# A change to a kernel

A Trainium2 kernel in raw Bass. Each change is traced through the code before it is run; then its result is given, and at the end why.

## The inputs

From the reference program:

~~~python
kernel_name = 'mk_decoder_postln_d1_seqx_r4_81aeb2'
~~~

The reference program's inputs, by name, type and shape:

~~~text
x: float32 [8, 112, 256]
ctx_1024: float32 [8, 375, 256]
mask_1x1xSxS2_ik0: int32 [1, 1, 112, 375]
L0_attn_w_qkv: float32 [256, 3072]
L0_attn_w_out: float32 [1024, 256]
L0_attn_b_out: float32 [256]
L0_xattn_Wq: float32 [256, 256]
L0_xattn_bq: float32 [256]
L0_xattn_Wk: float32 [256, 256]
L0_xattn_bk: float32 [256]
L0_xattn_Wv: float32 [256, 256]
L0_xattn_bv: float32 [256]
L0_xattn_Wo: float32 [256, 256]
L0_xattn_bo: float32 [256]
L0_ffn_up: float32 [8, 512, 256]
L0_ffn_gate: float32 [8, 512, 256]
L0_ffn_down: float32 [8, 256, 512]
L0_ffn_router: float32 [8, 256]
L0_ffn_w_up_s: float32 [512, 256]
L0_ffn_w_gate_s: float32 [512, 256]
L0_ffn_w_down_s: float32 [256, 512]
~~~

## The kernel

This version passes the check below. Parts that the changes do not touch are left out, as marked.

~~~python
from contextlib import ExitStack
import concourse.bass as bass
from concourse import mybir
dt = mybir.dt
F32, F32R, BF16, I32, U32 = dt.float32, dt.float32r, dt.bfloat16, dt.int32, dt.uint32
ALU = mybir.AluOpType
ACT = mybir.ActivationFunctionType
AX = mybir.AxisListType
B, S, C = 8, 112, 256
KC = C // 128
H = 16
D1 = 64
INNER = H * D1
G1 = 4
S2 = 375
KT = 3
SK = S2 // KT
D2 = C // H
# ... lines 19 to 26 left out
STRIPS = 4
GROUPS = H // STRIPS
SLOTS = B * GROUPS
RING = 2 * STRIPS
FEWEST_TILES = -(-T // TILE)
EXTRA_TILES = ROUTED_TILES - FEWEST_TILES
# ... lines 33 to 38 stand in the diff
    with ctx:
        def sb(name, shape, d=F32):
            return ctx.enter_context(nc.sbuf_tensor(name, shape, d))
        def sem(name):
# ... lines 43 to 49 stand in the diff
        minus_half = sb("minus_half", [128, 1])
        xres = sb("xres", [128, NT, C])
        x2T = sb("x2T", [128, KC, T])
        wx = sb("wx", [128, 4, KC, C])
        cols = sb("cols", [128, 2, KC])
# ... lines 55 to 61 left out
        xT = x2T[:, :, :].rearrange("p k n -> p (k n)").rearrange("p (i k n) -> p i k n", i=PAIRS, k=KC)
# ... lines 63 to 69 left out
        top = [0]
        def carve(n):
            top[0] += n
            assert top[0] <= ARENA
            return arena[:, top[0] - n:top[0]]
# ... lines 75 to 90 stand in the diff
        qz = sb("qz", [128, 2, KC, 2, 2, S])
        v2_all = sb("v2", [128, 2 * KT * H * VP])
        v2 = v2_all[0:SK, :].rearrange("p (b k h d) -> p b k h d", b=2, k=KT, h=H)
        qscale = sb("qscale", [128, 2, S_PAIR])
        parity = sb("parity", [128, 2])
        x1T = sb("x1T", [128, KC, T])
        p2_all = sb("p2", [128, RING * S2])
        p2 = [p2_all[0:S, j * S2:(j + 1) * S2] for j in range(RING)]
        pT_all = sb("pT2", [128, RING * KT * S])
        pT2 = pT_all[:, :].rearrange("p (r t n) -> p r t n", r=RING, t=KT)
        nm2 = sb("nm2", [S, H])
        oT2 = sb("oT2", [128, 4, S])
        o2 = sb("o2", [S, C])
        rc2 = sb("rc2", [S, H])
        on2T = x1T
        mask_i = sb("mask_i", [S, S2], I32)
        mask0 = sb("mask0", [S, S2])
        allm = sb("allm", [S, 1])
# ... lines 109 to 116 stand in the diff
        routerT = sb("routerT", [128, KC, E])
        upto = qscale[:, 0, 0:128]
        ones = sb("ones", [128, 128])
        used = qz[:, 0].rearrange("p m a j n -> p (m a j n)")
# ... lines 121 to 144 left out
        gr = p2_all[:, 2 * C:2 * C + HID]
        zr = p2_all[:, 0:C]
        shared_r = p2_all[:, 4 * C:5 * C + 1]
        fin = [p2_all[:, j * C:(j + 1) * C] for j in (6, 7)]
# ... lines 149 to 153 left out
        pause = sem("pause")
        consts = sem("consts")
        w_loaded = {n: sem(f"w_{n}") for n in ("out", "x", "small", "mask", "shared")}
        w_qk, w_v = sems("w_qk", 8), sems("w_v", 2)
        w_first, w_experts = sem("w_first"), sem("w_experts")
        xT_loaded = sems("xT_loaded", 2)
# ... lines 160 to 166 stand in the diff
        ot1 = sems("ot1", 2)
        wout1 = sem("wout1")
        xb1 = sem("xb1")
        y1, st1, ag1, ve1, rstd1, x1_done = (sem(n) for n in ("y1", "st1", "ag1", "ve1", "rstd1", "x1_done"))
        ctx_loaded = sems("ctx_loaded", 2)
        prep = sem("prep")
        q_any = sem("q_any")
        v2_ones = sem("v2_ones")
        xb2 = sem("xb2")
        x1t_pe, x1t_sb, q_pe, q_sb = (sem(n) for n in ("x1t_pe", "x1t_sb", "q_pe", "q_sb"))
        k_pe, k_sb, v_pe, v_sb = sem("k_pe"), sem("k_sb"), sem("v_pe"), sem("v_sb")
        scores2, max2, exp2, turn2 = sem("scores2"), sem("max2"), sem("exp2"), sem("turn2")
        pt2_act, pt2_dve = sem("pt2_act"), sem("pt2_dve")
        pv2 = sem("pv2")
        ot2 = sem("ot2")
        on_pe, rc_done, on_sb, ont_pe, ont_sb = (sem(n) for n in ("on_pe", "rc_done", "on_sb", "ont_pe", "ont_sb"))
        wo_pe = sem("wo_pe")
        y2, st2, ag2, ve2, rstd2, x2_done = (sem(n) for n in ("y2", "st2", "ag2", "ve2", "rstd2", "x2_done"))
        x2t_pe, x2t_sb = sem("x2t_pe"), sem("x2t_sb")
        lgt_sb = sem("lgt_sb")
        s_logit, s_route, s_incl, s_eload = sem("s_logit"), sem("s_route"), sem("s_incl"), sem("s_eload")
        sh_gu, sh_g, sh_h, sh_y, sh_ysb = (sem(n) for n in ("sh_gu", "sh_g", "sh_h", "sh_y", "sh_ysb"))
        scattered, tokens, shared_out = sem("scattered"), sem("tokens"), sem("shared_out")
        xs_loaded, shared_in = sem("xs_loaded"), sem("shared_in")
        xst_pe, xst_sb, gu_pe, g_sb, h_sb, ht_pe, ht_sb, yr_pe = (
# ... lines 192 to 203 stand in the diff
            return eng.value_load(extra_i[0:1, 0:1], min_val=0, max_val=EXTRA_TILES) + FEWEST_TILES
        def width(grp):
            return min(SH, T - grp * SH)
        block = ctx.enter_context(nc.Block())
        @block.sync
        def _(sp):
# ... lines 210 to 213 left out
            for c in range(2):
                sp.dma_start(wv1[:, c], a["wv1"][:, c]).then_inc(w_v[c], 16)
            sp.dma_start(xT[:, 1:], a["xT"][:, 1:]).then_inc(xT_loaded[1], 16)
            sp.dma_start(wout, a["wout"]).then_inc(w_loaded["out"], 16)
            sp.dma_start(xres[:], a["x"]).then_inc(w_loaded["x"], 16)
            for j, n in enumerate(("b_out", "bv", "bo")):
                sp.dma_start(rows[:, j, :], a[n].to_broadcast([128, C])).then_inc(w_loaded["small"], 16)
# ... lines 221 to 230 left out
            sp.wait_ge(consts, 3)
# ... lines 232 to 270 left out
        def _(g):
            g.memset(ident[:], 0.0).then_inc(consts, 1)
            g.memset(minus_half[:], -0.5).then_inc(consts, 1)
            g.memset(blank[:, 0:C], 0.0)
            g.iota(blank[:, C:C + 1], pattern=[[0, 1]], base=1 << 20, channel_multiplier=1,
                   allow_small_or_imprecise_dtypes=True).then_inc(consts, 1)
            g.wait_ge(consts, 3)
            g.affine_select(out=ident[:], in_=ident[:], compare_op=ALU.not_equal, fill=1.0, base=0,
# ... lines 279 to 284 stand in the diff
            g.wait_ge(consts, 5)
            g.iota(steps7[:], pattern=[[TILE, 7]], base=0, channel_multiplier=0,
                   allow_small_or_imprecise_dtypes=True).then_inc(consts, 1)
            g.iota(eidx[:], pattern=[[1, E]], base=0, channel_multiplier=0,
                   allow_small_or_imprecise_dtypes=True).then_inc(consts, 1)
            g.iota(tiles_i[:], pattern=[[1, ROUTED_TILES]], base=0, channel_multiplier=0,
                   allow_small_or_imprecise_dtypes=True).then_inc(consts, 1)
# ... lines 292 to 295 left out
            for t in range(NT):
                if t >= 2:
                    g.wait_ge(y1, t - 1)
# ... lines 299 to 304 left out
            def add_bo(t):
                g.wait_ge(x1_done, t + 1)
                if t < 2:
                    g.wait_ge(y1, NT)
# ... lines 309 to 319 left out
            g.affine_select(out=upto, in_=ones[:], compare_op=ALU.is_ge, fill=0.0, base=0,
                            pattern=[[1, 128]], channel_multiplier=-1).then_inc(consts, 1)
# ... lines 322 to 349 left out
        def _(pe):
            def project_qk(n):
# ... lines 352 to 357 left out
                elif n == 8:
                    pe.wait_ge(xT_loaded[1], 16)
                if n in (8, 9) or n >= 8 and u in (4, 5) or n >= 16 and u in (0, 1):
                    pe.wait_ge(v1_sb, 2 * (n // 4) - 2 + n % 2 + 1)
                elif n >= 2:
                    pe.wait_ge(qk_sb, n - 1)
                J = PE_J1[n % 2]
                for m in range(2):
                    if n == 0:
                        pe.wait_ge((w_first, w_qk[0])[m], 16)
                    for k in range(KC):
                        mm = pe.matmul(J[:, m * S_PAIR:(m + 1) * S_PAIR], wqk[:, 2 * u + m, k, :], xT[:, i, k, :],
                                       start=(k == 0), stop=(k == KC - 1))
# ... lines 371 to 386 stand in the diff
                for g in range(2):
                    if pair:
                        pe.wait_ge(exp1[g], b + 1)
# ... lines 390 to 424 stand in the diff
                pe.wait_ge(ot1[0], t + 2)
                if t == 0:
                    pe.wait_ge(w_loaded["out"], 16)
                    pe.wait_ge(prep, 7)
                else:
                    pe.wait_ge(y1, t)
                for k in range(8):
                    mm = pe.matmul(PE_W1[:, 0:C], oT1[:, k, t * TILE:(t + 1) * TILE], wout[:, k, :], start=(k == 0), stop=(k == 7))
                mm.then_inc(wout1, 1)
            def turn_x1(t, M=PE_M2):
                pe.wait_ge(x1_done, t + 1)
                for k in range(KC):
                    mm = pe.transpose(M[:, k * TILE:(k + 1) * TILE], xres[:, t, k * 128:(k + 1) * 128], ident[:])
# ... lines 438 to 457 left out
            def between1(b, c):
                J = PE_J1[c % 2]
                if b < B - 1 and c < 2:
                    project_v1(b + 1, c)
                elif b < B - 2:
                    project_qk(8 + 4 * b + c - 2)
                elif b == B - 2:
                    if c == 2:
                        pe.wait_ge(w_loaded["small"], 16 * 10)
                    if c < 4:
                        pe.wait_ge(v1_sb, 2 * B - 3 + c)
                        project_k(c - 2, 0, J)
                    else:
                        pe.wait_ge(k_sb, c - 3)
                        project_v(c - 4, 0, J)
                elif c < 2:
                    pe.wait_ge(v_sb, c + 1)
                    turn_x1(c, J)
                elif c == 2:
                    pe.wait_ge(x1t_sb, 1)
                    project_v(2, 0, J)
                elif c == 3:
                    project_q(0, J)
                elif c == 4:
                    pe.wait_ge(v_sb, KT)
                    project_k(0, 1, J)
                else:
                    pe.wait_ge(q_sb, 1)
                    project_k(1, 1, J)
            pe.wait_ge(consts, 3)
            for _ in range(WARM):
                pe.matmul(PE_M2[:, 0:C], blank[:, 0:128], blank[:, 0:C], start=True, stop=True)
            for n in range(8):
                project_qk(n)
            for c in range(2):
                project_v1(0, c)
            for b in range(B):
                score1(0, b)
                if b >= 2:
                    out1(b - 2)
                between1(b, 0)
                if b < 2:
                    between1(b, 1)
# ... lines 501 to 514 stand in the diff
                    pe.wait_ge(prep, 5)
                    pe.matmul(PE_W1[:, 0:S], anyw, ident[0:S, 0:S], start=True, stop=True).then_inc(q_any, 1)
            def score2(n):
                b, g = n // GROUPS, n % GROUPS
                lent_banks_back(n)
                if n == 0:
                    pe.wait_ge(exp1[2], B)
                    pe.wait_ge(exp1[3], B)
                    pe.wait_ge(k_sb, 2 * KC)
                else:
                    pe.wait_ge(max2, n * STRIPS)
# ... lines 526 to 528 left out
                m, par = g // 2, g % 2
                for r in range(STRIPS):
                    rows_r = slice(32 * r, 32 * r + 32)
                    mm = pe.matmul(PE_S2[r][0:S, 0:S2], qz[rows_r, b // 2 % 2, m, par, b % 2, :], kT2[rows_r, b % 2, m, :],
                                   start=True, stop=True)
                mm.then_inc(scores2, 1)
# ... lines 535 to 541 stand in the diff
                    pe.wait_ge(pt2_act, n * 3 - 2)
                elif r == 1:
                    pe.wait_ge(pt2_act, n * 3 - 1)
                elif n + 1 < SLOTS:
                    pe.wait_ge(max2, (n + 1) * STRIPS + r - 1)
                i = n * STRIPS + r
                for t in range(KT):
                    mm = pe.transpose(PE_T2[r][0:SK, t * S:(t + 1) * S], p2[i % RING][:, t * SK:(t + 1) * SK], ident[0:S, 0:S])
                mm.then_inc(turn2, 1)
            def value2(n):
# ... lines 552 to 554 left out
                if g == 0:
                    pe.wait_ge(v_sb, b * KT + KT)
                    if b == 0:
                        pe.wait_ge(ot1[0], B)
                    else:
                        pe.wait_ge(ot2, b)
                for t in range(KT):
                    for r in range(STRIPS):
                        mm = pe.matmul(PE_V2[VP * r:VP * r + VP, g * S:(g + 1) * S], v2[:, b % 2, t, g * STRIPS + r, :],
                                       pT2[0:SK, (n * STRIPS + r) % RING, t, :], start=(t == 0), stop=(t == KT - 1))
                mm.then_inc(pv2, 1)
            def turn_o(b, M=PE_M2):
                pe.wait_ge(ot2, b + 1)
                for n in range(4):
                    mm = pe.transpose(M[0:S, n * 128:(n + 1) * 128], oT2[:, n, :], ident[:])
                mm.then_inc(on_pe, 1)
            def turn_on(b, M=PE_M2):
                pe.wait_ge(on_sb, b + 1)
                for k in range(KC):
                    mm = pe.transpose(M[:, k * S:(k + 1) * S], o2[:, k * 128:(k + 1) * 128], ident[0:S, 0:S])
# ... lines 575 to 580 left out
            def turn_x2(t, M=PE_L2):
                pe.wait_ge(x2_done, t + 1)
                for k in range(KC):
                    mm = pe.transpose(M[:, k * TILE:(k + 1) * TILE], xres[:, t, k * 128:(k + 1) * 128], ident[:])
# ... lines 585 to 604 left out
            def between(n, place):
                b, g = n // GROUPS, n % GROUPS
                if place == 1:
                    pe.wait_ge(max2, n * STRIPS + 3)
# ... lines 609 to 612 left out
                if (g, place) == (0, 2) and 1 <= b < B - 1:
                    if b == 1:
                        pe.wait_ge(x1t_sb, NT)
                    elif b == 2:
# ... lines 617 to 628 left out
                if (g, place) == (2, 0) and b >= 1:
                    if b in (2, 4):
                        pe.wait_ge(q_sb, b // 2 + 2)
                    elif b + 1 < B:
# ... lines 633 to 714 left out
            logits_t(NT - 1, 1, bank[7])
            for t in range(NT):
                if t in (0, NT - 1):
                    pe.wait_ge(lgt_sb, 2 if t == 0 else 3)
                mm = pe.transpose(bank[6][:, t * E:(t + 1) * E], lgT[:, t * TILE:(t + 1) * TILE], ident[0:E, 0:E])
# ... lines 720 to 723 left out
            pe.matmul(bank[1][:, 0:NT * E], upto, onehot.rearrange("p b e -> p (b e)"), start=True, stop=True)
            pe.matmul(bank[1][:, NT * E:2 * NT * E], ones[:], onehot.rearrange("p b e -> p (b e)"),
# ... lines 726 to 734 left out
            XB, GB, UB, HB, YB = bank[0], bank[2], bank[4], bank[1], bank[6]
            def head_tile(t, first):
# ... lines 737 to 739 left out
                for k in range(KC):
                    mm = pe.transpose(XB[:, k * 128:(k + 1) * 128], xs[:, k * 128:(k + 1) * 128], ident[:])
# ... lines 742 to 753 left out
            def turn_h(t, first):
# ... lines 755 to 757 left out
                for m in range(HT):
                    mm = pe.transpose(HB[:, m * 128:(m + 1) * 128], hr[:, m * 128:(m + 1) * 128], ident[:])
# ... lines 760 to 801 left out
            down(tiles - 1, d, False)
        @block.scalar
        def _(act):
            def evac_v(c, b):
# ... lines 806 to 825 stand in the diff
            def evac_x1(t, M=PE_M2):
                act.wait_ge(x1t_pe, t + 1)
                act.activation(x1T[:, :, t * TILE:(t + 1) * TILE], M[:, 0:KC * TILE].rearrange("p (k n) -> p k n", k=KC),
                               ACT.Copy).then_inc(x1t_sb, 1)
            def evac_on(b):
                act.wait_ge(ont_pe, b + 1)
                act.activation(on2T[:, :, b * S:(b + 1) * S], PE_M2[:, 0:KC * S].rearrange("p (k n) -> p k n", k=KC),
                               ACT.Copy).then_inc(ont_sb, 1)
            def evac_x2(t, M=PE_L2):
                act.wait_ge(x2t_pe, t + 1)
                act.activation(x2T[:, :, t * TILE:(t + 1) * TILE], M[:, 0:KC * TILE].rearrange("p (k n) -> p k n", k=KC),
                               ACT.Copy).then_inc(x2t_sb, 1)
            act.dma_start(xT[:, 0], a["xT"][:, 0]).then_inc(xT_loaded[0], 16)
            for c in range(2):
                evac_v(c, 0)
            for b in range(B):
                exps(0, b)
                exps(1, b)
                if b < B - 1:
                    evac_v(0, b + 1)
                else:
                    evac_x1(0, PE_J1[0])
                exps(2, b)
                if b < B - 1:
                    evac_v(1, b + 1)
                else:
                    evac_x1(1, PE_J1[1])
                exps(3, b)
                if b == B - 2:
                    for m in range(KC):
                        evac_k(m, 0, PE_J1[m])
                evac_o(0, b)
                if b == B - 1:
                    evac_k(0, 1, PE_J1[0])
                    evac_k(1, 1, PE_J1[1])
                evac_o(1, b)
            def exps2(n, r):
                i = n * STRIPS + r
                act.wait_ge(max2, i + 1)
                act.activation(p2[i % RING], p2[i % RING], ACT.Exp, bias=nm2[:, i % H:i % H + 1], scale=-1.0).then_inc(exp2, 1)
            def evac_pt(n, r):
                i = n * STRIPS + r
                act.wait_ge(turn2, i + 1)
                if n >= 2:
                    act.wait_ge(pv2, n - 1)
                act.activation(pT2[0:SK, i % RING], PE_T2[r][0:SK, 0:KT * S].rearrange("p (k n) -> p k n", k=KT),
                               ACT.Copy).then_inc(pt2_act, 1)
# ... lines 873 to 892 left out
            for n in range(SLOTS):
                before_exps(n)
                if n >= 1:
                    evac_pt(n - 1, 0)
                exps2(n, 0)
                if n >= 1:
                    evac_pt(n - 1, 1)
                exps2(n, 1)
                between(n, 0)
                if n >= 1:
                    evac_pt(n - 1, 2)
# ... lines 904 to 906 left out
            evac_pt(SLOTS - 1, 0)
            evac_pt(SLOTS - 1, 1)
            evac_x2(NT - 2)
            evac_pt(SLOTS - 1, 2)
            def evac_logits(n, t0, t1, bk):
                act.wait_ge(s_logit, n)
                act.activation(lgT[:, t0 * TILE:t1 * TILE], bk[0:E, 0:(t1 - t0) * TILE], ACT.Copy).then_inc(lgt_sb, 1)
            def shared_silu(n):
# ... lines 915 to 917 left out
                act.activation(gs[:, 0:width(n // HT)], bank[2 + 2 * (n % 2)][:, 0:width(n // HT)], ACT.Silu).then_inc(sh_g, 1)
            evac_logits(1, 0, 4, bank[0])
            evac_on(B - 1)
            evac_logits(2, 4, NT - 1, bank[1])
# ... lines 922 to 925 left out
            def tile_silu(t, first):
# ... lines 927 to 929 left out
                act.activation(gr[:], bank[2][:], ACT.Silu).then_inc(g_sb, 1)
            def evac_h(t, first):
# ... lines 932 to 934 left out
                act.activation(hrT, bank[1][:].rearrange("p (k n) -> p k n", k=HT), ACT.Copy).then_inc(ht_sb, 1)
# ... lines 936 to 944 left out
        def _(v):
            def evac_qk(n):
                i, u = n // 8, n % 8
                v.wait_ge(qk_pe, n + 1)
                if i >= 2:
                    v.wait_ge(scores1[3], 2 * i - 2)
                dst = (qT if u < 4 else kT)[i % 2][:, 2 * (u % 4):2 * (u % 4) + 2, :]
                v.tensor_scalar(dst, PE_J1[n % 2][:, 0:2 * S_PAIR].rearrange("p (k n) -> p k n", k=2),
                                D1 ** -0.5 if u < 4 else 1.0, None, ALU.mult).then_inc(qk_sb, 1)
            def rowmax(g, b):
# ... lines 955 to 973 stand in the diff
                v.tensor_tensor(ybuf[:, p], src, xb[:, p], ALU.add).then_inc(sy, 1)
                v.wait_ge(sy, b + 1)
                v.bn_stats(stats[:, p], ybuf[:, p]).then_inc(ss, 1)
                v.wait_ge(ss, b + 1)
# ... lines 978 to 981 left out
            def ln1_a(t):
                layernorm_a(PE_W1[:, 0:C], wout1, xb1, t, t % 2, y1, st1, ag1, ve1)
            def ln1_b(t):
                p = t % 2
                v.wait_ge(rstd1, t + 1)
                v.tensor_scalar(xres[:, t], ybuf[:, p], mv[:, p, 0:1], rstd[:, p:p + 1], ALU.subtract, ALU.mult).then_inc(x1_done, 1)
            def mask_bias():
                v.wait_ge(w_loaded["mask"], 16)
                v.tensor_scalar(mask0[:], mask_i[:], 0.0, None, ALU.is_equal).then_inc(prep, 1)
                v.wait_ge(prep, 1)
                v.tensor_reduce(allm[:], mask0[:], AX.X, ALU.min).then_inc(prep, 1)
                v.wait_ge(prep, 2)
                v.tensor_scalar(anym[:], allm[:], -1.0, 1.0, ALU.mult, ALU.add).then_inc(prep, 1)
                v.wait_ge(prep, 3)
                v.wait_ge(consts, 5)
                v.tensor_scalar(anyw, ones[0:S, :], anym[:], None, ALU.mult).then_inc(prep, 1)
                v.tensor_scalar(bias[:], mask0[:], anym[:], MASKED, ALU.mult, ALU.mult).then_inc(prep, 1)
            def query_scale():
                v.wait_ge(q_any, 1)
                v.wait_ge(consts, 4)
                v.tensor_reduce(parity[:], ident[:].rearrange("p (a two d) -> p two a d", two=2, d=D2), AX.XY, ALU.add).then_inc(prep, 1)
                v.wait_ge(prep, 6)
                for par in range(2):
                    last = v.tensor_scalar(qscale[:, par].rearrange("p (j n) -> p j n", j=2),
                                           PE_W1[:, 0:S].unsqueeze(1).to_broadcast([128, 2, S]),
                                           parity[:, par:par + 1], -D2 ** -0.5, ALU.mult, ALU.mult)
                last.then_inc(prep, 1)
            def evac_q(i, M=PE_M2):
                v.wait_ge(q_pe, i + 1)
                if i == 0:
                    v.wait_ge(prep, 7)
                if i >= 2:
                    v.wait_ge(scores2, (2 * i - 2) * GROUPS)
                for m in range(KC):
                    last = v.scalar_tensor_tensor(out=qz[:, i % 2, m].rearrange("p a j n -> p a (j n)"),
                                                  in0=M[:, m * S_PAIR:(m + 1) * S_PAIR].unsqueeze(1).to_broadcast([128, 2, S_PAIR]),
                                                  scalar=cols[:, 0, m:m + 1], in1=qscale[:], op0=ALU.add, op1=ALU.mult)
                last.then_inc(q_sb, 1)
            def evac_v(t, b, M=PE_M2):
                v.wait_ge(v_pe, b * KT + (t + 1))
                v.tensor_tensor(v2[:, b % 2, t, :, 0:D2], M[0:SK, 0:C].rearrange("p (h d) -> p h d", h=H),
# ... lines 1023 to 1065 stand in the diff
                    query_scale()
            def mask_and_max(n, r):
                i = n * STRIPS + r
                v.wait_ge(scores2, n + 1)
                if i >= RING:
                    v.wait_ge(turn2, i - RING + 1)
                v.sem_inc(pause, 1)
                v.tensor_tensor_reduce(p2[i % RING], PE_S2[r][0:S, 0:S2], bias[:], 1.0, 3e38, ALU.add, ALU.min,
                                       accum_out=nm2[:, i % H:i % H + 1]).then_inc(max2, 1)
            def evac_pt2(n):
                i = n * STRIPS + STRIPS - 1
# ... lines 1077 to 1079 left out
                v.tensor_copy(pT2[0:SK, i % RING], PE_T2[STRIPS - 1][0:SK, 0:KT * S].rearrange("p (k n) -> p k n", k=KT)).then_inc(pt2_dve, 1)
# ... lines 1081 to 1085 left out
            def normalise2(b, M=PE_M2):
                o = M[0:S, :].rearrange("p (h d) -> p h d", h=H)
                v.wait_ge(on_pe, b + 1)
                v.reciprocal(rc2[:].unsqueeze(2), o[:, :, D2:D2 + 1]).then_inc(rc_done, 1)
                v.wait_ge(rc_done, b + 1)
                v.tensor_tensor(o2[:].rearrange("p (h d) -> p h d", h=H), o[:, :, 0:D2],
                                rc2[:].unsqueeze(2).to_broadcast([S, H, D2]), ALU.mult).then_inc(on_sb, 1)
            def ln2_a(t):
                layernorm_a(PE_M2[:, 0:C], wo_pe, xb2, t, t % 2, y2, st2, ag2, ve2)
            def ln2_b(t):
                p = t % 2
                v.wait_ge(rstd2, t + 1)
                v.tensor_scalar(xres[:, t], ybuf[:, p], mv[:, p, 0:1], rstd[:, p:p + 1], ALU.subtract, ALU.mult).then_inc(x2_done, 1)
            def between(n, place):
# ... lines 1100 to 1106 left out
                if (g, place) == (0, 3) and b >= 1:
                    evac_v(2, b, PE_L2)
                if (g, place) == (1, 0) and b >= 3:
                    ln2_b(b - 3)
                if (g, place) == (1, 4) and b in (2, 4):
                    evac_q(b // 2 + 1)
                if (g, place) == (2, 2) and b == 0:
                    evac_q(1)
# ... lines 1115 to 1118 left out
                if (g, place) == (2, 3) and b + 1 < B:
                    evac_v(0, b + 1, PE_L2)
                if (g, place) == (3, 3) and b + 1 < B:
                    evac_v(1, b + 1, PE_L2)
# ... lines 1123 to 1141 left out
            def shared_product(k):
                v.wait_ge(sh_g, k + 1)
                v.wait_ge(sh_gu, 2 * k + 2)
                v.tensor_tensor(hTs[:, k % HT, 0:width(k // HT)], gs[:, 0:width(k // HT)], bank[3 + 2 * (k % 2)][:, 0:width(k // HT)], ALU.mult).then_inc(sh_h, 1)
# ... lines 1146 to 1151 left out
            v.tensor_copy(lgT[:, (NT - 1) * TILE:T], bank[7][0:E, 0:TILE]).then_inc(lgt_sb, 1)
            shared_product(0)
            v.wait_ge(s_logit, 4)
            chain(v.tensor_copy(logit, bank[6][:, 0:NT * E].rearrange("p (b e) -> p b e", b=NT)))
# ... lines 1156 to 1161 left out
            v.wait_ge(consts, 9)
            chain(v.tensor_tensor(onehot, eidx[:].unsqueeze(1).to_broadcast([128, NT, E]),
                                  tidx[:, :, 0:1].to_broadcast([128, NT, E]), ALU.is_equal))
# ... lines 1165 to 1167 left out
            chain(v.tensor_copy(incl, bank[1][:, 0:NT * E].rearrange("p (b e) -> p b e", b=NT)))
            v.memset(cnt[:, 0, :], 0.0)
            chain(v.memset(ends[:, 0:1], 0.0))
            for b in range(NT):
                chain(v.tensor_tensor(cnt[:, b + 1, :], bank[1][:, (NT + b) * E:(NT + b + 1) * E], cnt[:, b, :], ALU.add))
            shared_product(2)
            chain(v.tensor_tensor(fills, steps7[:].unsqueeze(1).to_broadcast([128, E, 7]),
                                  cnt[:, NT, :].unsqueeze(2).to_broadcast([128, E, 7]), ALU.is_lt))
# ... lines 1176 to 1185 left out
            chain(v.scalar_tensor_tensor(out=incl, in0=ends[:, 0:E].unsqueeze(1).to_broadcast([128, NT, E]), scalar=float(TILE),
                                         in1=pos, op0=ALU.mult, op1=ALU.add))
            chain(v.tensor_tensor(pos, incl, onehot, ALU.mult))
# ... lines 1189 to 1191 left out
            chain(v.tensor_tensor(past, tiles_i[:].unsqueeze(2).to_broadcast([1, ROUTED_TILES, E - 1]),
                                  ends[0:1, 1:E].unsqueeze(1).to_broadcast([1, ROUTED_TILES, E - 1]), ALU.is_ge))
            chain(v.tensor_reduce(expertf[:], past, AX.X, ALU.add))
            chain(v.tensor_copy(expert[:], expertf[:]))
            chain(v.tensor_tensor(taken[:], tiles_i[:, FEWEST_TILES:], ends[0:1, E:E + 1].to_broadcast([1, EXTRA_TILES]), ALU.is_lt))
# ... lines 1197 to 1199 left out
            def shared_sum(b):
                v.wait_ge(sh_y, b + 1)
                v.tensor_tensor(ysh[:, b, 0:C], bank[6 + b % 2][:, 0:C], xres[:, b], ALU.add).then_inc(sh_ysb, 1)
# ... lines 1203 to 1209 left out
            def evac_x(t, first):
# ... lines 1211 to 1213 left out
                v.tensor_copy(xsT, bank[0][:, 0:KC * 128].rearrange("p (k n) -> p k n", k=KC)).then_inc(xst_sb, 1)
            def product(t, first):
# ... lines 1216 to 1219 left out
                v.tensor_tensor(hr[:], gr[:], bank[4][:], ALU.mult).then_inc(h_sb, 1)
            def finish(t, first, p=0):
# ... lines 1222 to 1225 left out
                v.tensor_tensor(zr, bank[6][:, 0:C], shared_r[:, 0:C], ALU.add).then_inc(sum3, 1)
# ... lines 1227 to 1237 left out
                v.tensor_scalar(fin[p], zr, mv3[:, 0:1], rs3[:, p:p + 1], ALU.subtract, ALU.mult).then_inc(done3, 1)
# ... lines 1239 to 1255 left out
def kernel(**inputs):
    import numpy as np
    import concourse.bacc as bacc
    from concourse.bass_utils import run_bass_kernel_spmd
    g = {k: np.asarray(v) for k, v in inputs.items()}
    def tiles(w):
        return np.ascontiguousarray(w.reshape(-1, 128, w.shape[1]).transpose(1, 0, 2))
    def split(w, n):
        return np.ascontiguousarray(w.reshape(KC, 128, n, -1).transpose(1, 2, 0, 3))
    def per_batch(x):
        return np.ascontiguousarray(x.transpose(0, 2, 1).reshape(B, KC, 128, -1).transpose(0, 2, 1, 3))
# ... lines 1267 to 1272 stand in the diff
    arrays = {
        "xT": split(g["x"].reshape(T, C).T, PAIRS),
        "x": np.ascontiguousarray(g["x"].reshape(NT, TILE, C).transpose(1, 0, 2)),
# ... lines 1276 to 1282 stand in the diff
        "bo": g["L0_xattn_bo"].reshape(1, C),
        "bq": np.ascontiguousarray(g["L0_xattn_bq"].reshape(KC, 128).T),
        "bk": np.ascontiguousarray(g["L0_xattn_bk"].reshape(KC, 128).T),
        "router": tiles(g["L0_ffn_router"].T),
# ... lines 1287 to 1290 left out
        "ug": np.stack([tiles(np.concatenate([a, b]).T) for a, b in zip(gates, ups)]),
        "dn": np.stack([tiles(d.T) for d in downs]),
# ... lines 1293 to 1299 left out
~~~

## The check

Each version is built for the chip and then run in the instruction-level simulator with its race detector on. The run must end, and the outputs must be finite and agree with the reference within bounds. A version can fail by a data race, a semaphore race, a deadlock, NaN or inf, wrong values, a read of memory that it has not written, or a refusal by the build. The simulator fills memory that was never written with NaN and refuses most reads of bytes that still belong to an earlier tile. The race detector takes semaphore waits and drains, with what follows from them, as order. Queue order serves between TensorE's matmuls and transposes, except in the row-tile case below; on another engine it does not order a compute instruction's write after an earlier compute instruction's read, whatever the distance. It also counts as data races, when nothing orders them, two engines on one PSUM bank and 32-partition quadrant, reads included; two matmuls from different row tiles of one tiling mode into one bank and quadrant; and two Pool instructions in which different Q7 cores both read or both write the same 16 partitions, the cores being counted from each operand's start partition. A wait on an engine's compute instruction covers its earlier compute instructions. Most reads of SBUF or PSUM bytes last written under another tensor's name are refused, padding included.

## Change 1, to the kernel above

~~~diff
--- before.py
+++ after.py
@@ -33,6 +33,8 @@
 PAIRS = B // 2
 NT = T // TILE
 S_PAIR = 2 * S
+SQ = 32
+QB = -(-S // SQ)
 WARM = 3
 def build(nc, a, out):
     ctx = ExitStack()
@@ -43,7 +45,8 @@
             return ctx.enter_context(nc.semaphore(name))
         def sems(name, n):
             return [sem(f"{name}_{j}") for j in range(n)]
-        bank = [ctx.enter_context(nc.psum_tensor(f"bank{j}", [128, 512], F32)) for j in range(8)]
+        banks = ctx.enter_context(nc.psum_tensor("banks", [128, 8 * 512], F32))
+        bank = [banks[:, j * 512:(j + 1) * 512] for j in range(8)]
         slots_x = nc.dram_tensor("slots_x", (ROUTED_TILES * TILE, C), F32, kind="Internal").ap()
         slots_s = nc.dram_tensor("slots_s", (ROUTED_TILES * TILE, C + 1), F32, kind="Internal").ap()
         ident = sb("ident", [128, 128])
@@ -75,16 +78,16 @@
         wqk = carve(KC * 2 * INNER).rearrange("p (u k n) -> p u k n", u=16, k=KC)
         wv1 = carve(KC * INNER).rearrange("p (c k n) -> p c k n", c=2, k=KC)
         wout = carve(INNER // 128 * C).rearrange("p (k n) -> p k n", n=C)
-        v1 = [carve(INNER)[0:S] for _ in range(2)]
+        v1 = [carve(INNER).rearrange("p (j n) -> p j n", j=QB) for _ in range(2)]
         qT = [carve(8 * S_PAIR).rearrange("p (k n) -> p k n", k=8) for _ in range(2)]
         kT = [carve(8 * S_PAIR).rearrange("p (k n) -> p k n", k=8) for _ in range(2)]
         oT1 = carve(8 * T).rearrange("p (k n) -> p k n", k=8)
         by_expert = arena[:, :].rearrange("p (e n) -> p e n", e=E)
         ug = by_expert[:, :, 0:UG].rearrange("p e (k n) -> p e k n", k=KC)
         dn = by_expert[:, :, UG:UG + DN].rearrange("p e (k n) -> p e k n", k=HT)
-        nm1 = sb("nm1", [S, H])
-        rs1 = sb("rs1", [S, H])
-        rc1 = sb("rc1", [S, H])
+        nm1 = sb("nm1", [128, H])
+        rs1 = sb("rs1", [128, H])
+        rc1 = sb("rc1", [128, H])
         mid = sb("mid", [128, 1, 2 * KC * S2])
         ctxT = mid[:, 0, :].rearrange("p (b k n) -> p b k n", b=2, k=KC)
         kT2 = sb("kT2", [128, 2, KC, S2])
@@ -109,8 +112,9 @@
         anym = sb("anym", [S, 1])
         anyw = oT2[0:S, :, :].rearrange("p k n -> p (k n)")[:, 0:128]
         bias = mask0
-        p1 = [p2_all[0:S, j * G1 * S:(j + 1) * G1 * S].rearrange("p (k n) -> p k n", k=G1) for j in range(4)]
-        pT1 = [pT_all[0:S, j * G1 * S:(j + 1) * G1 * S].rearrange("p (k n) -> p k n", k=G1) for j in range(4)]
+        p1_all = p2_all[:, 0:4 * QB * 128].rearrange("p (g i n) -> p g i n", g=4, i=QB)
+        p1 = [p1_all[:, g] for g in range(4)]
+        pT1 = [pT_all[:, g * QB * 128:(g + 1) * QB * 128].rearrange("p (j n) -> p j n", j=QB) for g in range(4)]
         SH = 4 * TILE
         hTs = pT_all[:, 0:HT * SH].rearrange("p (k n) -> p k n", k=HT)
         gs = pT_all[:, HT * SH:(HT + 1) * SH]
@@ -160,7 +164,7 @@
         zeroed = sem("zeroed")
         qk_pe, qk_sb, v1_pe, v1_sb = sem("qk_pe"), sem("qk_sb"), sem("v1_pe"), sem("v1_sb")
         scores1 = sems("scores1", 4)
-        max1, norm1, turn1, pt1 = sem("max1"), sem("norm1"), sem("turn1"), sem("pt1")
+        max1, norm1, turned1, padded1 = sem("max1"), sem("norm1"), sem("turned1"), sem("padded1")
         exp1 = sems("exp1", 4)
         rcp1 = sem("rcp1")
         pv1 = sems("pv1", 2)
@@ -192,12 +196,13 @@
             sem(n) for n in ("xst_pe", "xst_sb", "gu_pe", "g_sb", "h_sb", "ht_pe", "ht_sb", "yr_pe"))
         sum3, ids_sb, stats3, aggr3, ve3s, rstd3, done3, stored = (
             sem(n) for n in ("sum3", "ids_sb", "stats3", "aggr3", "ve3s", "rstd3", "done3", "stored"))
-        PE_S1, PE_J1, PE_T1, PE_U1, PE_W1 = bank[0:2], bank[2:4], bank[4], bank[5:7], bank[7]
+        PE_S1, PE_J1, PE_U1, PE_W1 = bank[0:2], bank[2:4], bank[4:8], bank[7][:, 256:512]
+        U1_ALL = banks[:, 4 * 512:8 * 512].rearrange("p (c n) -> p c n", c=STRIPS)
         PE_S2, PE_V2, PE_M2 = bank[0:STRIPS], bank[5], bank[6]
         PE_T2 = (bank[4], bank[7], PE_S2[0], PE_S2[1])
         PE_L2 = PE_S2[2]
-        def head1(g, n):
-            return 2 * G1 * (g // 2) + 2 * n + g % 2
+        def block1(j, full=True):
+            return SQ if full or (j + 1) * SQ <= S else S - j * SQ
         ROUTE_ONEHOT, ROUTE_SLOTS, ROUTE_EXPERTS = 4, 13 + NT, 19 + NT
         def routed_tiles(eng):
             eng.wait_ge(s_route, ROUTE_EXPERTS)
@@ -279,6 +284,7 @@
                             pattern=[[-1, 128]], channel_multiplier=1).then_inc(consts, 1)
             g.wait_ge(consts, 4)
             g.memset(ones[:], 1.0).then_inc(consts, 1)
+            g.memset(p1_all[:, :, :, S:128], 0.0).then_inc(padded1, 1)
             g.memset(v2_all[:], 0.0).then_inc(v2_ones, 1)
             g.wait_ge(v2_ones, 1)
             g.memset(v2[:, :, :, :, D2:D2 + 1], 1.0).then_inc(v2_ones, 1)
@@ -371,16 +377,22 @@
                 mm.then_inc(qk_pe, 1)
             def project_v1(b, c):
                 if b == 0:
-                    pe.wait_ge(w_v[c], 16)
+                    for half in range(2):
+                        pe.wait_ge(w_v[half], 16)
                     pe.wait_ge(qk_sb, 7 + c)
                 elif b == 1:
                     pe.wait_ge(v1_sb, c + 1)
                     pe.wait_ge(xT_loaded[1], 16)
                 else:
                     pe.wait_ge(qk_sb, 4 * b + 3 + c)
-                for k in range(KC):
-                    mm = pe.matmul(PE_J1[c][0:S, :], xT[:, b // 2, k, (b % 2) * S:(b % 2 + 1) * S], wv1[:, c, k, :],
-                                   start=(k == 0), stop=(k == KC - 1))
+                for j in (2 * c, 2 * c + 1):
+                    m = block1(j, b % 2 == 0)
+                    at = (b % 2) * S + j * SQ
+                    for k in range(KC):
+                        for strip in range(STRIPS):
+                            mm = pe.matmul(PE_J1[c][SQ * strip:SQ * strip + m, (j % 2) * 256:(j % 2) * 256 + 256],
+                                           xT[:, b // 2, k, at:at + m], wv1[:, strip // 2, k, (strip % 2) * 256:(strip % 2) * 256 + 256],
+                                           start=(k == 0), stop=(k == KC - 1))
                 mm.then_inc(v1_pe, 1)
             def score1(pair, b):
                 pe.wait_ge(qk_sb, 8 * (b // 2) + (8 if pair else 6))
@@ -390,35 +402,32 @@
                     elif b >= 1:
                         pe.wait_ge(exp1[g + 2], b)
                 cols_b = slice((b % 2) * S, (b % 2 + 1) * S)
-                for n in range(G1):
-                    for g in (2 * pair, 2 * pair + 1):
-                        h = head1(g, n)
-                        r = slice(64 * (h % 2), 64 * (h % 2) + 64)
-                        mm = pe.matmul(PE_S1[g % 2][0:S, n * S:(n + 1) * S], qT[b // 2 % 2][r, h // 2, cols_b],
-                                       kT[b // 2 % 2][r, h // 2, cols_b], start=True, stop=True)
-                        if n == G1 - 1:
-                            mm.then_inc(scores1[g], 1)
-            def turn(g, b):
-                if b == 0:
-                    pe.wait_ge(consts, 4)
-                pe.wait_ge(norm1, b * 4 + (g + 1))
-                if b * 4 + g >= 1:
-                    pe.wait_ge(pt1, b * 4 + g)
-                for n in range(G1):
-                    mm = pe.transpose(PE_T1[0:S, n * S:(n + 1) * S], p1[g][:, n, :], ident[0:S, 0:S])
-                mm.then_inc(turn1, 1)
+                for i in range(QB):
+                    m = block1(i, b % 2 == 0)
+                    at = (b % 2) * S + i * SQ
+                    for strip in range(STRIPS):
+                        for par in range(2):
+                            r = slice(64 * par, 64 * par + 64)
+                            mm = pe.matmul(PE_S1[par][SQ * strip:SQ * strip + m, i * 128:i * 128 + S],
+                                           qT[b // 2 % 2][r, 4 * pair + strip, at:at + m],
+                                           kT[b // 2 % 2][r, 4 * pair + strip, cols_b], start=True, stop=True)
+                            if (i, strip) == (QB - 1, STRIPS - 1):
+                                mm.then_inc(scores1[2 * pair + par], 1)
             def value1(pair, b):
-                pe.wait_ge(pt1, b * 4 + (2 * pair + 2))
+                pe.wait_ge(turned1, b * 4 + (2 * pair + 2))
                 if pair == 0:
                     pe.wait_ge(v1_sb, 2 * b + 2)
                 if b >= 1:
                     pe.wait_ge(ot1[pair], b)
-                for n in range(G1):
-                    for g in (2 * pair, 2 * pair + 1):
-                        h = head1(g, n)
-                        col = (h // 2 % 4) * S
-                        mm = pe.matmul(PE_U1[pair][64 * (h % 2):64 * (h % 2) + 64, col:col + S],
-                                       v1[b % 2][:, h * D1:(h + 1) * D1], pT1[g][:, n, :], start=True, stop=True)
+                for j in range(QB):
+                    n = block1(j, False)
+                    for par in range(2):
+                        at = (2 * pair + par) * D1
+                        for strip in range(STRIPS):
+                            rows_s = slice(SQ * strip, SQ * strip + n)
+                            mm = pe.matmul(PE_U1[strip][64 * par:64 * par + 64, pair * S:(pair + 1) * S],
+                                           v1[b % 2][rows_s, j, at:at + D1], pT1[2 * pair + par][rows_s, j, 0:S],
+                                           start=(j == 0), stop=(j == QB - 1))
                 mm.then_inc(pv1[pair], 1)
             def out1(t):
                 pe.wait_ge(ot1[1], t + 2)
@@ -501,14 +510,8 @@
                 score1(1, b)
                 if b >= 2:
                     between1(b, 1)
-                turn(0, b)
-                between1(b, 2)
-                turn(1, b)
-                between1(b, 3)
-                turn(2, b)
-                between1(b, 4)
-                turn(3, b)
-                between1(b, 5)
+                for c in range(2, 6):
+                    between1(b, c)
                 value1(0, b)
                 value1(1, b)
                 if b == 1:
@@ -535,7 +538,8 @@
             def turn2_(n, r):
                 pe.wait_ge(exp2, n * STRIPS + r + 1)
                 if n == 0 and r == 0:
-                    pe.wait_ge(pt1, 4 * B)
+                    pe.wait_ge(ot1[0], B)
+                    pe.wait_ge(ot1[1], B)
                 elif n == 0 and r == 1:
                     pe.wait_ge(y1, NT)
                 elif r == 0:
@@ -806,20 +810,20 @@
                 act.wait_ge(v1_pe, 2 * b + c + 1)
                 if b >= 2:
                     act.wait_ge(pv1[1], b - 1)
-                act.activation(v1[b % 2][:, 512 * c:512 * (c + 1)], PE_J1[c][0:S, :], ACT.Copy).then_inc(v1_sb, 1)
+                act.activation(v1[b % 2][:, 2 * c:2 * c + 2].rearrange("p j n -> p (j n)"), PE_J1[c][:, :], ACT.Copy).then_inc(v1_sb, 1)
             def exps(g, b):
                 act.wait_ge(max1, b * 4 + (g + 1))
                 if b >= 1:
-                    act.wait_ge(turn1, b * 4 + (g - 3))
-                for n in range(G1):
-                    h = G1 * g + n
-                    e = act.activation(p1[g][:, n, :], PE_S1[g % 2][0:S, n * S:(n + 1) * S], ACT.Exp,
-                                       bias=nm1[:, h:h + 1], accum_out=rs1[:, h:h + 1])
+                    act.wait_ge(turned1, b * 4 + (g - 3))
+                for i in range(QB):
+                    n = QB * g + i
+                    e = act.activation(p1[g][:, i, 0:S], PE_S1[g % 2][:, i * 128:i * 128 + S], ACT.Exp,
+                                       bias=nm1[:, n:n + 1], accum_out=rs1[:, n:n + 1])
                 e.then_inc(exp1[g], 1)
             def evac_o(half, b):
                 act.wait_ge(pv1[half], b + 1)
                 act.activation(oT1[:, 4 * half:4 * half + 4, b * S:(b + 1) * S],
-                               PE_U1[half][:, 0:4 * S].rearrange("p (k n) -> p k n", k=4), ACT.Copy).then_inc(ot1[half], 1)
+                               U1_ALL[:, :, half * S:(half + 1) * S], ACT.Copy).then_inc(ot1[half], 1)
             def evac_k(m, b, J=PE_M2):
                 act.wait_ge(k_pe, b * KC + (m + 1))
                 act.activation(kT2[:, b % 2, m, :], J[:, 0:S2], ACT.Identity, bias=cols[:, 1, m:m + 1]).then_inc(k_sb, 1)
@@ -955,19 +959,22 @@
                 v.wait_ge(scores1[g], b + 1)
                 if b >= 1:
                     v.wait_ge(exp1[g], b)
-                v.tensor_reduce(nm1[:, G1 * g:G1 * g + G1], PE_S1[g % 2][0:S, 0:G1 * S].rearrange("p (k n) -> p k n", k=G1),
+                v.tensor_reduce(nm1[:, QB * g:QB * g + QB], PE_S1[g % 2].rearrange("p (i n) -> p i n", i=QB)[:, :, 0:S],
                                 AX.X, ALU.max, negate=True).then_inc(max1, 1)
             def normalise(g, b):
-                c = slice(G1 * g, G1 * g + G1)
+                c = slice(QB * g, QB * g + QB)
                 v.wait_ge(exp1[g], b + 1)
                 v.reciprocal(rc1[:, c], rs1[:, c]).then_inc(rcp1, 1)
                 v.wait_ge(rcp1, b * 4 + (g + 1))
-                v.tensor_tensor(p1[g], p1[g], rc1[:, c].unsqueeze(2).to_broadcast([S, G1, S]), ALU.mult).then_inc(norm1, 1)
-            def evac_pt(g, b):
-                v.wait_ge(turn1, b * 4 + (g + 1))
+                v.tensor_tensor(p1[g][:, :, 0:S], p1[g][:, :, 0:S], rc1[:, c].unsqueeze(2).to_broadcast([128, QB, S]), ALU.mult).then_inc(norm1, 1)
+            def turn_blocks(g, b):
+                v.wait_ge(norm1, b * 4 + (g + 1))
                 if b >= 1:
                     v.wait_ge(pv1[g // 2], b)
-                v.tensor_copy(pT1[g], PE_T1[0:S, 0:G1 * S].rearrange("p (k n) -> p k n", k=G1)).then_inc(pt1, 1)
+                elif g == 0:
+                    v.wait_ge(padded1, 1)
+                v.transpose(pT1[g].rearrange("p j (i a) -> p i j a", i=QB),
+                            p1[g].rearrange("p i (j a) -> p i j a", j=QB)).then_inc(turned1, 1)
             def layernorm_a(src, done, added, b, p, sy, ss, sa, sv):
                 v.wait_ge(done, b + 1)
                 v.wait_ge(added, b + 1)
@@ -1023,43 +1030,38 @@
                                 rows[0:SK, 1, :].rearrange("p (h d) -> p h d", h=H), ALU.add).then_inc(v_sb, 1)
             for n in range(8):
                 evac_qk(n)
+            def drain1(b, c):
+                if b < B - 2:
+                    evac_qk(8 + 4 * b + c)
+                elif b == B - 2 and c >= 2:
+                    if c == 2:
+                        v.wait_ge(v2_ones, 2)
+                    evac_v(c - 2, 0, PE_J1[c - 2])
+                elif b == B - 1 and c == 0:
+                    evac_v(2, 0, PE_J1[0])
+                elif b == B - 1 and c == 1:
+                    evac_q(0, PE_J1[1])
             for b in range(B):
                 rowmax(0, b)
                 rowmax(1, b)
                 normalise(0, b)
                 if b >= 2:
                     ln1_a(b - 2)
+                turn_blocks(0, b)
+                normalise(1, b)
                 rowmax(2, b)
-                normalise(1, b)
-                if b == B - 1:
-                    evac_pt(0, b)
                 rowmax(3, b)
-                if b < B - 1:
-                    evac_pt(0, b)
-                normalise(2, b)
+                turn_blocks(1, b)
                 if b >= 2:
                     ln1_b(b - 2)
-                if b < B - 2:
-                    evac_qk(8 + 4 * b)
-                if b == B - 1:
-                    evac_v(2, 0, PE_J1[0])
-                evac_pt(1, b)
+                drain1(b, 0)
+                normalise(2, b)
+                drain1(b, 1)
+                turn_blocks(2, b)
+                drain1(b, 2)
                 normalise(3, b)
-                if b < B - 2:
-                    evac_qk(9 + 4 * b)
-                if b == B - 1:
-                    evac_q(0, PE_J1[1])
-                evac_pt(2, b)
-                if b < B - 2:
-                    evac_qk(10 + 4 * b)
-                if b == B - 2:
-                    v.wait_ge(v2_ones, 2)
-                    evac_v(0, 0, PE_J1[0])
-                evac_pt(3, b)
-                if b < B - 2:
-                    evac_qk(11 + 4 * b)
-                if b == B - 2:
-                    evac_v(1, 0, PE_J1[1])
+                turn_blocks(3, b)
+                drain1(b, 3)
                 if b == 0:
                     mask_bias()
                 if b == 1:
@@ -1267,6 +1269,8 @@
     def by_group(w, axis):
         split = w.shape[:axis] + (2, STRIPS, 2, D2) + w.shape[axis + 1:]
         return np.ascontiguousarray(np.swapaxes(w.reshape(split), axis + 1, axis + 2).reshape(w.shape))
+    def by_strip(w):
+        return np.ascontiguousarray(w.reshape(C, 2, STRIPS, 2, D1).transpose(0, 2, 1, 3, 4).reshape(C, INNER))
     gates = list(g["L0_ffn_gate"]) + [g["L0_ffn_w_gate_s"]]
     ups = list(g["L0_ffn_up"]) + [g["L0_ffn_w_up_s"]]
     downs = list(g["L0_ffn_down"]) + [g["L0_ffn_w_down_s"]]
@@ -1276,7 +1280,7 @@
         "ctxT": per_batch(g["ctx_1024"]),
         "mask": np.ascontiguousarray(g["mask_1x1xSxS2_ik0"].reshape(S, S2)),
         "wqk": split(g["L0_attn_w_qkv"][:, 0:2 * INNER], 16),
-        "wv1": split(g["L0_attn_w_qkv"][:, 2 * INNER:], 2),
+        "wv1": split(by_strip(g["L0_attn_w_qkv"][:, 2 * INNER:]), 2),
         "wout": tiles(g["L0_attn_w_out"]),
         "b_out": g["L0_attn_b_out"].reshape(1, C),
         "bv": by_group(g["L0_xattn_bv"], 0).reshape(1, C),
~~~

### Trace

1. The hunks in order.
- Constants: `SQ = 32`, `QB = -(-112 // 32) = 4`.
- PSUM: one tensor `banks` [128, 4096]; `bank[j]` are 512-column slices.
- `v1` becomes [128, 4, 256]; `nm1`, `rs1`, `rc1` get 128 partitions.
- `p1` becomes 4 × [128, 4, 128] in `p2_all`, `pT1` the same in `pT_all`.
- Semaphores `turn1`, `pt1` go; `turned1`, `padded1` come.
- `PE_U1 = bank[4:8]`, `PE_W1 = bank[7][:, 256:512]`, `U1_ALL` over banks 4 to 7; `block1` replaces `head1`.
- Pool: memset of `p1_all[:, :, :, S:128]`.
- PE: `project_v1`, `score1`, `value1` tiled by 32-partition strips; `turn` removed; `turn2_` waits on `ot1`.
- ACT: `evac_v`, `exps`, `evac_o` reshaped.
- DVE: `rowmax`, `normalise` reshaped; `turn_blocks` replaces `evac_pt`; loop reordered with `drain1`.
- Host: `by_strip` on `wv1`.

2. Sizes. `p1_all` takes 4·4·128 = 2048 columns of `p2_all` (8·375 = 3000); `pT1` takes 2048 of 8·3·112 = 2688. `carve(INNER)` is unchanged at 1024 = 4·256. All fit.

3. `block1`. For even b, `block1(3, True)` = 32, so columns 96..128 of a 224-wide pair are read, in bounds and written. For odd b it gives 112 − 96 = 16, `at = 112 + 96 = 208`, end 224. Partitions 16..31 of each strip are then not written in block 3, but `rowmax`, `exps` and `evac_v` read all 128. Were they written earlier? b = 0 is even and fills them: `score1` with m = 32 in `PE_S1`, `project_v1(0, c)` with m = 32 over all 512 columns of `PE_J1[c]`. The stale rows are finite; in `value1` only `n = block1(3, False)` = 16 rows are contracted, and `pT1[...][rows_s, j, 0:S]` drops query columns 112..127. No unwritten read results.

4. Accumulation flags in `project_v1`. Each strip writes its own quadrant. Block j runs k = 0, 1 to the end before block j+1 issues `start=True` in the same bank, which clears bits only. The sums survive.

5. Accumulation flags in `value1`. Output is `PE_U1[strip][64*par:..., pair*S:(pair+1)*S]`: one bank per row strip, `par` in separate quadrant pairs, start at j = 0. `value1(0, b)` finishes before `value1(1, b)` starts in the same banks. `out1` runs its eight matmuls into bank 7 columns 256..512 without interleaving. Row tiles go to different banks; in `score1` the two 64-row tiles go to `PE_S1[0]` and `PE_S1[1]`. No group is broken.

6. Layout. Head = 2(4·pair + strip) + par. `by_strip` reorders columns to (strip, pair, par, d), so strip s takes `wv1[:, s//2, k, (s%2)*256:...]`, and `at = (2*pair+par)*D1` picks the head. The DVE transpose moves block (i, j) of `p1` to `pT1[:, j, i*32:...]` within the quadrant. `oT1` chunk 4·half + strip matches `U1_ALL[:, strip]`. The padding of `p1` is written by Pool and covered by `v.wait_ge(padded1, 1)` at b = 0, g = 0. Values line up.

7. Waits lost with `turn`: `consts ≥ 4`, `norm1`, `pt1`. `turn_blocks` waits `norm1 ≥ 4b+g+1` and `pv1[g//2] ≥ b`; `exps(g, b)` waits `turned1 ≥ 4(b−1)+g+1` before overwriting `p1[g]`. `value1(0, b)` waits `turned1 ≥ 4b+2`, `value1(1, b)` waits `4b+4`. The SBUF chain p1 → pT1 is ordered.

8. Bank sharing between the halves. Before the change `PE_U1[0]` was bank 5 and `PE_U1[1]` bank 6. Now both halves live in banks 4 to 7, columns 0..112 and 112..224, all four quadrants. Can ACT read one half while PE writes the other? The lines:
- PE: `value1(0, b)` ends `mm.then_inc(pv1[0], 1)`; the next statement is `value1(1, b)`.
- ACT: `evac_o(0, b)`: `act.wait_ge(pv1[half], b + 1)`, then reads `U1_ALL[:, :, 0:112]` and increments `ot1[0]`.
- `value1(1, b)` waits `turned1 ≥ 4b+4` and, for b ≥ 1, `ot1[1] ≥ b`.

9. b = 0 by hand. `evac_o(0, 0)` starts once `pv1[0]` = 1 and reads banks 4..7 on partitions 0..127. `value1(1, 0)` waits only `turned1 ≥ 4`, then writes `PE_U1[strip][0:64, 112:224]` and `[64:128, 112:224]`.
- Does `turned1 = 4` follow from `evac_o(0, 0)`? It comes from `turn_blocks(3, 0)`, after `normalise(3, 0)`, which waits `exp1[3] ≥ 1`. `exps(3, 0)` stands before `evac_o(0, 0)` on ACT, so that wait does not cover it. The `drain1(0, c)` waits are on `qk_pe`, incremented before `value1(0, 0)`.
- Does `evac_o(0, 0)` wait for the end of `value1(1, 0)`? It waits `pv1[0]` only; its ACT predecessors wait `max1` and `v1_pe`, all earlier.
Neither direction is ordered. The Trainium skill, "PSUM — Partial Sum Buffer", states that two engines on one bank and quadrant collide even at disjoint columns, and the check counts this as a data race.

10. Later trips. At b = 3, `value1(1, 3)` waits `ot1[1] ≥ 3`, which is `evac_o(1, 2)`, not `evac_o(0, 3)`. At b = 7 likewise. Also `value1(0, b+1)` waits `ot1[0] ≥ b+1` only; against `evac_o(1, b)` it is ordered through `turned1` ← `exp1[1]` of b+1, later on ACT. That second pair closes; the first recurs on every trip.

11. Bank 7 shared with `PE_W1`. `ln1_a(0)` on DVE reads bank 7 columns 256..512 at b = 2, before `turn_blocks(0, 2)`; `value1(0, 2)` waits `turned1 ≥ 10`, so PE follows the read. `out1(0)` waits `ot1[1] ≥ 2` and `ot1[0] ≥ 2`, after both evacuations of b = 1. At b = 1 the `anyw` matmul into `PE_W1[:, 0:S]` follows `value1(1, 1)` with only `prep ≥ 5` printed, while `evac_o(1, 1)` may read bank 7; `query_scale` then reads it on DVE without an `ot1` wait. This is a second unordered pair, met later.

12. Deadlock in the new DVE order, b = 0. `rowmax(2, 0)` needs `score1(1, 0)`, which waits `exp1[0]`, `exp1[1] ≥ 1`, both independent of later DVE work. `between1(0, 2)` is `project_qk(8)`, waiting `v1_sb ≥ 3`, given by `evac_v(0, 1)` before `exps(2, 0)`. `project_qk(10)` waits `qk_sb ≥ 9` from `drain1(0, 0)`, `project_qk(11)` waits 10 from `drain1(0, 1)`; both precede `turn_blocks(2, 0)`. `drain1(0, 2)` needs `qk_pe ≥ 11`, issued before `value1`. No cycle forms. At b = 7, `drain1(7, 0)` needs `project_v(2, 0)`, which waits `x1t_sb ≥ 1` from ACT before `exps(2, 7)`; the wait is met.

13. Legality. Matmul operands start at partitions 0, 32, 64, 96 on both sides, outputs stay within one bank, and the transpose works on 32×32 blocks in SBUF. What the builder accepts for a four-dimensional `v.transpose` or a four-bank activation read is not printed; the Trainium skill, "Advanced Engine Details and Errata", allows one instruction to read several PSUM banks on trn2.

14. Weighing. Values, counts and first writes hold. The first fault is that of step 9: `evac_o(0, 0)` on ACT and `value1(1, 0)` on PE share banks 4 to 7 in every quadrant with no wait between them, on any schedule. The bank 7 pair of step 11 ranks second. The forecast is a data race, a PSUM bank conflict at b = 0.

Verdict before the run: it fails with a data race (chance of passing: 4 in 100).

### Result

The version failed with a data race.

~~~text
PsumBankConflict: PSUM bank conflict (core 0): Activation READ(banks) and the earlier PE WRITE(banks) both use PSUM bank 4, partitions 0-31, and nothing orders them: the earlier instruction is PE instruction #228 and engine Activation is only synchronized with PE instructions through #211.
Prior Instruction I-655 :  PE Matmult out=[dt.float32@banks_set+2160:[[4096, 64], [1, 112]]] in=[dt.float32@pT2_set+1280:[[2688, 32], [1, 112]], dt.float32@arena_set+8832:[[24576, 32], [1, 64]]] start_tensor_calc=False stop_tensor_calc=False tile_size=(32, 64) tile_position=(0, 0) 
Current Instruction I-4234 : ACT Activation wait:S[pv1_0]>=1 out=[dt.float32@arena_set+17408:[[24576, 128], [896, 4], [1, 112]]] in=[dt.float32@banks_set+2048:[[4096, 128], [512, 4], [1, 112]], 0, 1, 0] func=ActivationFunctionType.Copy  update:S[ot1_0]++1
~~~

## Trying a fix

Step 9 found it: `evac_o(0, 0)`, I-4234, waits `pv1_0` >= 1 and reads bank 4, while I-655 is `value1(1, 0)`, PE #228, past synchronized #211. `evac_o` must wait for both halves; step 11's `anyw` matmul needs `ot1[1]` at 2.

~~~diff
--- before.py
+++ after.py
@@ -517,4 +517,5 @@
                 if b == 1:
                     pe.wait_ge(prep, 5)
+                    pe.wait_ge(ot1[1], 2)
                     pe.matmul(PE_W1[:, 0:S], anyw, ident[0:S, 0:S], start=True, stop=True).then_inc(q_any, 1)
             def score2(n):
@@ -822,5 +823,5 @@
                 e.then_inc(exp1[g], 1)
             def evac_o(half, b):
-                act.wait_ge(pv1[half], b + 1)
+                act.wait_ge(pv1[1], b + 1)
                 act.activation(oT1[:, 4 * half:4 * half + 4, b * S:(b + 1) * S],
                                U1_ALL[:, :, half * S:(half + 1) * S], ACT.Copy).then_inc(ot1[half], 1)
~~~

`pv1[1]` at b + 1 puts both `value1` calls before either evacuation; `turned1` keeps the next trip's writes behind them. The new `ot1[1]` wait puts the `anyw` matmul behind the b = 1 reads, and `q_any` carries that to DVE. `value1(1, b)` needs only `exps(3, b)` and the previous trip's `ot1[1]`, both earlier on ACT, so no cycle forms. Left-out uses of banks 5 to 7 after the loop, and values never yet compared, remain the risk. Chance of passing: 84 in 100.

The patched version passed the check.

The pass confirms that the patched waits order these accesses in the simulator; it was not run on a chip. It cures the fault and gives up `evac_o(0, b)` overlapping `value1(1, b)`. No run tested the `anyw` wait alone. The forecast's "needs only `exps(3, b)`" is false: `turned1` also rests on `drain1`, whose `evac_v(0, 0, PE_J1[0])` at b = 6 likely needs `evac_k`, still before `evac_o`.

## Why change 1 failed

Two engines on one PSUM bank and quadrant collide even at disjoint columns, by the check and by the Trainium skill, "PSUM — Partial Sum Buffer". Before the change `PE_U1[0]` was bank 5 and `PE_U1[1]` bank 6, so a semaphore per half was enough.

By that page a chip would raise `PSUM_COLLISION` and could read wrong data where the two overlap (not run).

The trace in hindsight. The forecast of a data race at b = 0 was right. Steps 8 and 9 decided it and hold. The doubt of step 13 is settled: the build accepted the four-dimensional `v.transpose` and the four-bank activation read. The pass of the patched version, which keeps the layout and the DVE order, bears out steps 3 to 6 and 12 in the simulator. The bank 7 pair of step 11 was not reported by any run; its added wait was in place when the patched version ran. That `drain1(7, 0)` needs `project_v(2, 0)`, in step 12, rests partly on the left-out body of `project_v`; the wait on `x1t_sb` is printed.

To carry over. When a change packs two matmul outputs into disjoint columns of the same PSUM banks and quadrants, check that each evacuation is ordered against the matmuls of both outputs and that the next matmuls come after both evacuations; a semaphore per half orders addresses, not bank and quadrant.
